# A change to a kernel

A Trainium2 kernel in raw Bass. Each change is traced through the code before it is run; then its result is given, and at the end why.

## The inputs

From the reference program:

~~~python
kernel_name = 'mk_dlrm_tower_d1_rec_r8_466c62'
~~~

The reference program's inputs, by name, type and shape:

~~~text
dense_ctx: float32 [512, 16]
ids: int32 [512, 32]
tbl_0: float32 [125000, 64]
tbl_1: float32 [125000, 64]
tbl_2: float32 [125000, 64]
tbl_3: float32 [1000, 64]
tbl_4: float32 [12500, 64]
tbl_5: float32 [12500, 64]
tbl_6: float32 [1250, 64]
tbl_7: float32 [12500, 64]
tbl_8: float32 [1250, 64]
tbl_9: float32 [1000, 64]
tbl_10: float32 [1000, 64]
tbl_11: float32 [1000, 64]
tbl_12: float32 [12500, 64]
tbl_13: float32 [1250, 64]
tbl_14: float32 [1250, 64]
tbl_15: float32 [1250, 64]
tbl_16: float32 [1000, 64]
tbl_17: float32 [12500, 64]
tbl_18: float32 [12500, 64]
tbl_19: float32 [12500, 64]
tbl_20: float32 [1250, 64]
tbl_21: float32 [1250, 64]
tbl_22: float32 [1250, 64]
tbl_23: float32 [1250, 64]
tbl_24: float32 [1000, 64]
tbl_25: float32 [1250, 64]
tbl_26: float32 [1250, 64]
tbl_27: float32 [1000, 64]
tbl_28: float32 [1000, 64]
tbl_29: float32 [1250, 64]
tbl_30: float32 [1250, 64]
tbl_31: float32 [1250, 64]
W_top1: float32 [208, 512]
b_top1: float32 [512]
W_top2: float32 [512, 256]
b_top2: float32 [256]
W_top3: float32 [256, 1]
L0_rec_w0: float32 [128, 1024]
L0_rec_b0: float32 [128]
L0_rec_w1: float32 [128, 2048]
L0_rec_b1: float32 [128]
~~~

## The kernel

This version passes the check below.

~~~python
from contextlib import ExitStack
import concourse.bass as bass
from concourse import mybir
import numpy as np
F32 = mybir.dt.float32
F32R = mybir.dt.float32r
I32 = mybir.dt.int32
ALU = mybir.AluOpType
ACT = mybir.ActivationFunctionType
AX_X = mybir.AxisListType.X
P = 128
B, F, D = 512, 32, 64
H = 64
NC = B // P
ND = 4
N = ND * P
G = NC * D // ND
GC = D // ND
T1, T2 = 4, 16
XROWS = 48
BAND = 2 * F + 3
SLOTS = 5
GA = 6
LOADS = 6
P_NAMES = ["P0", "P1"]
Q_NAMES = ["Q%d" % j for j in range(T2 // 2)]
FILLED = Q_NAMES[2:]
LAST = G - 1
MODES = {
    "A": dict(P0="V", P1="F", S="V", Q0="F", Q1="V", Q2="F", Q3="V", Q4="F", Q5="V", Q6="F", Q7="V"),
    "B": dict(P0="V", P1="P", S="V", Q0="P", Q1="V", Q2="P", Q3="P", Q4="V", Q5="P", Q6="F", Q7="P"),
}
V_LAG = 2
LEAD = 3
def mode(g, name):
    return MODES["A" if g < GA else "B"][name]
def pairs(g):
    return (P_NAMES if g < LAST else []) + (Q_NAMES if g >= 0 else [])
def events(kind, g):
    if kind in ("mult", "used"):
        return pairs(g)
    if kind == "hi":
        return [n for n in pairs(g) if mode(g, n) != "F"]
    if kind in ("lo_v", "lo_p"):
        return [n for n in pairs(g) if mode(g, n) == kind[-1].upper()]
    if kind in ("slo_v", "slo_p"):
        return ["S"] if g < LAST and mode(g, "S") == kind[-1].upper() else []
    if kind == "fill":
        return FILLED if g >= 0 else []
    raise ValueError(kind)
def back(g, name, by):
    at, rel = pairs(g).index(name) - by, 0
    while at < 0:
        rel -= 1
        if g + rel < -1:
            return None
        at += len(pairs(g + rel))
    return rel, pairs(g + rel)[at]
def slot(g, name):
    return (sum(len(pairs(i)) for i in range(-1, g)) + pairs(g).index(name)) % SLOTS
class Step:
    def __init__(self, g, reg=None, reg0=0):
        self.g, self.reg, self.reg0 = g, reg, reg0
    def affine(self, value, per):
        return value if self.reg is None else self.reg * (2 * per) + (value - per * self.reg0)
    def count(self, kind, rel=0, name=None):
        g = self.g + rel
        before = sum(len(events(kind, i)) for i in range(-1, g))
        own = events(kind, g)
        value = before + (len(own) if name is None else own.index(name) + 1)
        return self.affine(value, len(events(kind, self.g)))
    def nth(self, rel=0, per=1, off=0):
        return self.affine(per * (self.g + rel + 1) + off, per)
def need(eng, sem, value):
    if not isinstance(value, int) or value > 0:
        eng.wait_ge(sem, value)
def steps(eng, body):
    start, end = GA + 4, LAST - 1
    for g in range(start):
        body(Step(g))
    with eng.Fori(start // 2, end // 2) as turn:
        for u in range(2):
            body(Step(start + u, turn, start))
    for g in range(end, G):
        body(Step(g))
def view(t, offset, dims):
    whole = t[:]
    return bass.AP(tensor=whole.tensor, offset=offset, ap=[list(whole.ap[0])] + [list(d) for d in dims])
def dlrm_tower(nc, dense_ctx, ids, tables, W_top1, b_top1, W_top2, b_top2, W_top3, w0, b0, w1, b1,
               eye, band_const, out):
    with ExitStack() as ctx:
        def sb(name, shape, dt=F32):
            return ctx.enter_context(nc.sbuf_tensor(name, shape, dt))
        def sem(name):
            return ctx.enter_context(nc.semaphore(name))
        emb = sb("emb", [P, F, NC, D])
        idx = sb("idx", [P, NC, F], I32)
        wf = sb("wf", [P, T1 + T2, P])
        wh = sb("wh", [P, T1 + T2, P], F32R)
        wl = sb("wl", [P, T1 + T2, P], F32R)
        wSf = sb("wSf", [P, P])
        wS = sb("wS", [P, P], F32R)
        ident = sb("ident", [P, P])
        bandf = sb("bandf", [P, BAND])
        spread = sb("spread", [P, len(FILLED) * 2, P], F32R)
        bias0 = sb("bias0", [P, 1])
        bias1 = sb("bias1", [P, 1])
        xd = sb("xd", [P, 2, LOADS, N])
        xs = sb("xs", [P, 2, N], F32R)
        xf = sb("xf", [F, N])
        stage = sb("stage", [P, ND, 3, F])
        zf = sb("zf", [P, SLOTS, 2, N])
        zh = sb("zh", [P, SLOTS, 2, N], F32R)
        zl = sb("zl", [P, SLOTS, 2, N], F32R)
        zSf = sb("zSf", [P, N])
        zS = sb("zS", [P, 2, N], F32R)
        hid = sb("hid", [P, 2, N])
        dir1 = sb("dir1", [P, N])
        dir2 = sb("dir2", [P, 2, N])
        acc1 = sb("acc1", [P, NC, N])
        acc2 = sb("acc2", [P, NC, N])
        wt1a = sb("wt1a", [P, B])
        wt1b = sb("wt1b", [P, B])
        wt1c = sb("wt1c", [16, B])
        wt2 = sb("wt2", [P, 4, 256])
        wt3 = sb("wt3", [P, 2])
        bt1 = sb("bt1", [P, 4])
        bt2 = sb("bt2", [P, 2])
        dense = sb("dense", [P, NC, 16])
        denseT = sb("denseT", [16, B])
        xd_flat = xd[:].rearrange("p a t n -> p (a t n)")
        w0_twice = xd_flat[:, 0:2048]
        w0_ext = xd_flat[:, 2048:4096]
        w1_nat = xd_flat[:, 4096:6144]
        zf_flat = zf[:].rearrange("p a t n -> p (a t n)")
        w1_ext = zf_flat[:, 0:4096]
        sym = zf_flat[:, 4096:4096 + 512]
        sym16 = zf_flat[:, 4608:4608 + 128]
        acc2_flat = acc2[:].rearrange("p c n -> p (c n)")
        w1_rot = acc2_flat
        zsum1, zsum2 = zf_flat[:, 0:512], zf_flat[:, 512:1024]
        act1 = zf_flat[:, 1024:3072].rearrange("p (m n) -> p m n", m=4)
        act2 = zf_flat[:, 3072:4096].rearrange("p (m n) -> p m n", m=2)
        yrow = zf_flat[0:1, 4096:4608]
        px = ctx.enter_context(nc.psum_tensor("px", [P, 4, N], F32))
        py1 = ctx.enter_context(nc.psum_tensor("py1", [P, N], F32))
        py2 = ctx.enter_context(nc.psum_tensor("py2", [P, N], F32))
        pt = ctx.enter_context(nc.psum_tensor("pt", [P, ND, P], F32))
        pw = ctx.enter_context(nc.psum_tensor("pw", [P, N], F32))
        x_dram = nc.dram_tensor("x_dram", [2, XROWS, N], F32, kind="Internal").ap()
        ids_in = sem("ids_in")
        consts_in = sem("consts_in")
        cin_in = sem("cin_in")
        top_in = sem("top_in")
        gathered = [sem("gathered%d" % c) for c in range(NC)]
        zeroed = sem("zeroed")
        w_doubled = sem("w_doubled")
        w_turned = sem("w_turned")
        w_high = sem("w_high")
        w_low = sem("w_low")
        s_low = sem("s_low")
        stage_hi = sem("stage_hi")
        stage_lo = sem("stage_lo")
        turned = sem("turned")
        xf_ready = sem("xf_ready")
        xs_ready = sem("xs_ready")
        x_stored = sem("x_stored")
        x_loaded = [sem("x_loaded0"), sem("x_loaded1")]
        mult = sem("mult")
        hi = sem("hi")
        lo_v = sem("lo_v")
        lo_p = sem("lo_p")
        used = sem("used")
        fill = sem("fill")
        s_mult = sem("s_mult")
        s_hi = sem("s_hi")
        slo_v = sem("slo_v")
        slo_p = sem("slo_p")
        y1_ready = sem("y1_ready")
        hid_ready = sem("hid_ready")
        dir1_ready = sem("dir1_ready")
        dir2_ready = sem("dir2_ready")
        acc1_v, acc1_p = sem("acc1_v"), sem("acc1_p")
        acc2_v, acc2_p = sem("acc2_v"), sem("acc2_p")
        zsum_ready = sem("zsum_ready")
        dense_turned, dense_ready = sem("dense_turned"), sem("dense_ready")
        top_mm, top_act = sem("top_mm"), sem("top_act")
        y_ready, y_out = sem("y_ready"), sem("y_out")
        lo_sem = {"V": lo_v, "P": lo_p}
        lo_kind = {"V": "lo_v", "P": "lo_p"}
        def need_low(eng, st, rel, name):
            m = mode(st.g + rel, name)
            need(eng, lo_sem[m], st.count(lo_kind[m], rel, name))
        def need_s_low(eng, st, rel):
            if st.g + rel < -1:
                return
            if mode(st.g + rel, "S") == "V":
                need(eng, slo_v, st.count("slo_v", rel))
            else:
                need(eng, slo_p, st.count("slo_p", rel))
        def pair_tiles(name):
            t = 2 * int(name[1])
            return (t, t) if name[0] == "P" else (T1 + t, t)
        def need_acc1(eng, st, rel):
            if st.g + rel < GA:
                need(eng, acc1_v, st.nth(rel))
            else:
                need(eng, acc1_p, st.nth(rel, off=-GA))
        def need_acc2(eng, st, rel):
            if st.g + rel < GA:
                need(eng, acc2_v, st.nth(rel))
            else:
                need(eng, acc2_p, st.nth(rel, off=-GA))
        def chunk_sum(acc, st, rel):
            if st.reg is None:
                return acc[:, (st.g + rel) // GC, :]
            return acc[:, bass.ds(st.nth(rel - 1) // GC, 1), :].rearrange("p a n -> p (a n)")
        def add_dir2(eng, done, st, rel):
            eng.wait_ge(dir2_ready, st.nth(rel))
            s = chunk_sum(acc2, st, rel)
            if st.g + rel > 0:
                need_acc2(eng, st, rel - 1)
            eng.tensor_tensor(s, s, dir2[:, (st.g + rel) % 2, :], ALU.add).then_inc(done, 1)
        def add_dir1(eng, done, st):
            eng.wait_ge(dir1_ready, st.nth(1))
            s = chunk_sum(acc1, st, 0)
            if st.g > 0:
                need_acc1(eng, st, -1)
            eng.tensor_tensor(s, s, dir1[:], ALU.add).then_inc(done, 2)
        block = ctx.enter_context(nc.Block())
        @block.sync
        def _(sp):
            sp.dma_start(idx[:], ids.rearrange("(c p) f -> p c f", p=P)).then_inc(ids_in, 16)
            sp.dma_start(ident[:], eye).then_inc(consts_in, 16)
            sp.dma_start(bandf[:], band_const).then_inc(consts_in, 16)
            sp.dma_start(w0_twice[:, 0:1024], w0).then_inc(cin_in, 16)
            sp.dma_start(w0_twice[:, 1024:2048], w0).then_inc(cin_in, 16)
            sp.dma_start(w1_nat, w1).then_inc(cin_in, 16)
            sp.dma_start(bias0[:], b0.rearrange("(p a) -> p a", a=1)).then_inc(consts_in, 16)
            sp.dma_start(bias1[:], b1.rearrange("(p a) -> p a", a=1)).then_inc(consts_in, 16)
            for half in range(2):
                sp.dma_start(wt1a[H * half:H * half + H, :], W_top1[0:H, :]).then_inc(top_in, 16)
            sp.dma_start(wt1b[:], W_top1[H:H + P, :]).then_inc(top_in, 16)
            sp.dma_start(wt1c[:], W_top1[H + P:H + P + 16, :]).then_inc(top_in, 16)
            sp.dma_start(wt2[:], W_top2.rearrange("(k p) n -> p k n", p=P)).then_inc(top_in, 16)
            sp.dma_start(wt3[:], W_top3.rearrange("(k p) n -> p (k n)", p=P), allow_slow_non_contiguous=True).then_inc(top_in, 16)
            sp.dma_start(bt1[:], b_top1.rearrange("(k p) -> p k", p=P), allow_slow_non_contiguous=True).then_inc(top_in, 16)
            sp.dma_start(bt2[:], b_top2.rearrange("(k p) -> p k", p=P), allow_slow_non_contiguous=True).then_inc(top_in, 16)
            sp.dma_start(dense[:], dense_ctx.rearrange("(c p) n -> p c n", p=P)).then_inc(top_in, 16)
            def load_x(st, rel):
                s = (st.g + rel) % 2
                sp.wait_ge(xf_ready, st.nth(rel))
                sp.dma_start(x_dram[s, 0:F, :], xf[:]).then_inc(x_stored, 16)
                sp.dma_start(x_dram[s, F:XROWS, :], xf[0:XROWS - F, :]).then_inc(x_stored, 16)
                sp.wait_ge(x_stored, st.nth(rel, 32))
                src = x_dram[s]
                def rows(r, dj):
                    return bass.AP(tensor=src.tensor, offset=src.offset + r * N, ap=[[dj * N, 4], [N, F], [1, N]])
                tiles = [(4, rows(0, 0)), (5, rows(16, 0))] + [(t, rows(4 * t, 1)) for t in range(T1)]
                for t, ap in tiles:
                    sp.dma_start(xd[:, s, t, :], ap).then_inc(x_loaded[s], 16)
            sp.wait_ge(w_turned, 6)
            load_x(Step(0), 0)
            load_x(Step(1), 0)
            def step(st):
                if st.g + 2 < G:
                    load_x(st, 2)
            steps(sp, step)
            sp.wait_ge(y_ready, 1)
            sp.dma_start(out.rearrange("b a -> a b"), yrow).then_inc(y_out, 16)
            sp.wait_ge(y_out, 16)
        @block.gpsimd
        def _(pool):
            pool.wait_ge(ids_in, 16)
            for c in range(NC):
                for f in range(F):
                    pool.indirect_dma_start(
                        out=emb[:, f, c, :], out_offset=None, in_=tables[f],
                        in_offset=bass.IndirectOffsetOnAxis(ap=idx[:, c, f:f + 1], axis=0),
                    ).then_inc(gathered[c], 16)
            def low(st, rel, name):
                if mode(st.g + rel, name) != "P":
                    return
                s = slot(st.g + rel, name)
                pool.wait_ge(hi, st.count("hi", rel, name))
                pool.tensor_tensor(zl[:, s], zf[:, s], zh[:, s].bitcast(F32), ALU.subtract).then_inc(lo_p, 1)
            def step(st):
                if st.g < GA:
                    return
                for name in pairs(st.g):
                    low(st, 0, name)
                    if name == "P1" and mode(st.g, "S") == "P":
                        pool.wait_ge(s_hi, st.nth(1))
                        s = (st.g + 1) % 2
                        pool.tensor_tensor(zS[H:P, s], zSf[H:P], zS[H:P, s].bitcast(F32),
                                           ALU.subtract).then_inc(slo_p, 1)
                    if name == "Q2" and st.g > GA:
                        add_dir2(pool, acc2_p, st, -1)
                    if name == "Q6" and st.g % 2 == 0 and st.g < LAST:
                        add_dir1(pool, acc1_p, st)
            pool.wait_ge(acc1_v, GA)
            pool.wait_ge(acc2_v, GA)
            steps(pool, step)
            add_dir2(pool, acc2_p, Step(LAST), 0)
        @block.scalar
        def _(act):
            banks = [px[:, 0], px[:, 1], px[:, 2], px[:, 3], pw[:]]
            for b in range(5):
                act.wait_ge(w_turned, b + 1)
                dst = slice(4 * b, 4 * b + 4)
                act.activation(wh[:, dst].rearrange("p t n -> p (t n)"), banks[b], ACT.Copy).then_inc(w_high, 1)
                act.activation(wf[:, dst].rearrange("p t n -> p (t n)"), banks[b], ACT.Copy).then_inc(w_high, 1)
            act.wait_ge(w_turned, 6)
            act.activation(wS[:], pt[:, 0, :], ACT.Copy).then_inc(w_high, 1)
            act.activation(wSf[:], pt[:, 0, :], ACT.Copy).then_inc(w_high, 1)
            act.wait_ge(consts_in, 64)
            act.wait_ge(zeroed, 1)
            def stage_x(st, rel):
                if st.g + rel >= 1:
                    act.wait_ge(turned, st.nth(rel - 1))
                cols = emb[:].rearrange("p f c d -> p f (c d)")[:, :, bass.ds(st.nth(rel - 1, ND), ND)].rearrange("p f d -> p d f")
                act.activation(stage[:, :, 2, :], cols, ACT.Copy).then_inc(stage_hi, 1)
                act.activation(stage[:, :, 0, :].bitcast(F32R), cols, ACT.Copy).then_inc(stage_hi, 1)
            def copy_xf(st, rel):
                act.wait_ge(turned, st.nth(rel))
                if st.g + rel >= 1:
                    act.wait_ge(x_stored, st.nth(rel - 1, 32))
                act.activation(xf[:], pt[2 * F:3 * F].rearrange("p a n -> p (a n)"), ACT.Copy).then_inc(xf_ready, 1)
            def copy_xs(st, rel):
                if st.g + rel >= 2:
                    act.wait_ge(fill, st.count("fill", rel - 2))
                act.activation(xs[0:2 * F, (st.g + rel) % 2], pt[0:2 * F].rearrange("p a n -> p (a n)"),
                               ACT.Copy).then_inc(xs_ready, 1)
            def high(st, name):
                if mode(st.g, name) == "F":
                    return
                s = slot(st.g, name)
                act.wait_ge(mult, st.count("mult", 0, name))
                prev = back(st.g, name, SLOTS)
                if prev is not None:
                    act.wait_ge(used, st.count("used", *prev))
                act.activation(zh[:, s], zf[:, s], ACT.Copy).then_inc(hi, 1)
            def high_s(st):
                act.wait_ge(s_mult, st.nth(1))
                if st.g >= 1:
                    act.wait_ge(y1_ready, st.nth(-1))
                act.activation(zS[:, (st.g + 1) % 2], zSf[:], ACT.Copy).then_inc(s_hi, 1)
            def finish_1(st):
                s = (st.g + 1) % 2
                act.wait_ge(y1_ready, st.nth(1))
                if st.g >= 1:
                    act.wait_ge(mult, st.count("mult", -1, "Q7"))
                act.activation(hid[0:H, s], py1[0:H], ACT.Relu, bias=bias0[0:H]).then_inc(hid_ready, 1)
                act.activation(hid[H:P, s], py1[0:H], ACT.Relu, bias=bias0[0:H]).then_inc(hid_ready, 1)
                if s == 0 and st.g >= 1:
                    need_acc1(act, st, 0)
                act.activation(dir1[H * s:H * s + H], py1[H:P], ACT.Relu, bias=bias0[H:P]).then_inc(dir1_ready, 1)
            def finish_2(st, rel):
                act.wait_ge(used, st.count("used", rel, "Q7"))
                if st.g + rel >= 2:
                    need_acc2(act, st, rel - 2)
                act.activation(dir2[:, (st.g + rel) % 2], py2[:], ACT.Relu, bias=bias1[:]).then_inc(dir2_ready, 1)
            act.wait_ge(gathered[0], 16 * F)
            act.wait_ge(s_low, 3)
            for k in range(2):
                stage_x(Step(k), 0)
                copy_xf(Step(k), 0)
                copy_xs(Step(k), 0)
            start = Step(-1)
            for name in P_NAMES:
                high(start, name)
            high_s(start)
            finish_1(start)
            def step(st):
                if st.g == GA:
                    for c in range(1, NC):
                        act.wait_ge(gathered[c], 16 * F)
                for name in pairs(st.g):
                    high(st, name)
                    if name == "P1":
                        high_s(st)
                        if st.g + 2 < G:
                            stage_x(st, 2)
                    if name == "Q1" and st.g >= 1:
                        finish_2(st, -1)
                    if name == "Q4" and st.g < LAST:
                        finish_1(st)
                    if name == "Q6" and st.g + 2 < G:
                        copy_xf(st, 2)
                    if name == "Q7" and st.g + 2 < G:
                        copy_xs(st, 2)
            steps(act, step)
            finish_2(Step(LAST), 0)
            for m in range(4):
                act.wait_ge(top_mm, m + 1)
                act.activation(act1[:, m], px[:, m], ACT.Relu, bias=bt1[:, m:m + 1]).then_inc(top_act, 1)
            for m in range(2):
                act.wait_ge(top_mm, 4 + m + 1)
                act.activation(act2[:, m], (py1, py2)[m][:], ACT.Relu, bias=bt2[:, m:m + 1]).then_inc(top_act, 1)
            act.wait_ge(top_mm, 7)
            act.activation(yrow, pw[0:1, :], ACT.Copy).then_inc(y_ready, 1)
        @block.vector
        def _(dve):
            dve.memset(xs[2 * F:P].bitcast(F32), 0.0).then_inc(zeroed, 1)
            dve.memset(acc1[:], 0.0).then_inc(zeroed, 1)
            dve.wait_ge(cin_in, 48)
            dve.tensor_copy(w0_ext.rearrange("p (h a f) -> p h a f", a=2, f=F),
                            w0_twice[:, 0:1024].rearrange("p (h a f) -> p h a f", a=1, f=F)
                            .to_broadcast([P, F, 2, F])).then_inc(w_doubled, 1)
            dve.tensor_copy(w1_ext.rearrange("p (h a f) -> p h a f", a=2, f=F),
                            w1_nat.rearrange("p (h a f) -> p h a f", a=1, f=F)
                            .to_broadcast([P, H, 2, F])).then_inc(w_doubled, 1)
            dve.wait_ge(w_doubled, 2)
            straight = view(xd, 2048, [[1, 16], [2 * F + 1, F]])
            crossed = view(xd, 0, [[F, 16], [F + 1, F]])
            dve.tensor_tensor(sym.rearrange("p (r i) -> p r i", i=F), straight, crossed, ALU.add).then_inc(w_doubled, 1)
            dve.wait_ge(w_doubled, 3)
            dve.tensor_copy(sym[:, 0:F], view(xd, 2048, [[2 * F + 1, F]])).then_inc(w_doubled, 1)
            dve.tensor_copy(sym16.rearrange("p (j i) -> p j i", i=F),
                            view(xd, 2048 + 16, [[0, 4], [2 * F + 1, F]])).then_inc(w_doubled, 1)
            for odd in range(2):
                dve.tensor_copy(w1_rot[:, 1024 * odd:1024 * odd + 1024].rearrange("p (s u i) -> p s u i", u=2, i=F),
                                view(zf, odd, [[2, 16], [2 * F * F + 1, 2], [2 * F + 1, F]])).then_inc(w_doubled, 1)
            dve.wait_ge(consts_in, 64)
            t = 2 * int(FILLED[0][1])
            for dst, n, rot in ((0, 8 - t, 4 * t), (8 - t, 8, 1)):
                dve.tensor_copy(spread[:, dst:dst + n].rearrange("p t (j i) -> p t j i", i=F),
                                view(bandf, rot, [[4, n], [1, 4], [1, F]])).then_inc(w_doubled, 1)
            for b in range(5):
                dst = slice(4 * b, 4 * b + 4)
                dve.wait_ge(w_high, 2 * b + 2)
                dve.tensor_tensor(wl[:, dst], wf[:, dst], wh[:, dst].bitcast(F32), ALU.subtract).then_inc(w_low, 1)
            dve.wait_ge(w_high, 12)
            dve.tensor_tensor(wS[32:64], wSf[32:64], wS[32:64].bitcast(F32), ALU.subtract).then_inc(s_low, 1)
            dve.tensor_tensor(wS[96:128], wSf[96:128], wS[96:128].bitcast(F32), ALU.subtract).then_inc(s_low, 1)
            dve.wait_ge(top_in, 16 * 9)
            dve.wait_ge(s_low, 2)
            dve.wait_ge(dense_turned, 1)
            dve.tensor_copy(denseT[:], pt[0:16].rearrange("p a n -> p (a n)")).then_inc(s_low, 1)
            def stage_low(st, rel):
                dve.wait_ge(stage_hi, st.nth(rel, 2))
                dve.tensor_tensor(stage[:, :, 1, :], stage[:, :, 2, :], stage[:, :, 0, :],
                                  ALU.subtract).then_inc(stage_lo, 1)
            def slot_free(st, name):
                prev = back(st.g, name, SLOTS)
                if prev is None:
                    return
                if mode(st.g + prev[0], prev[1]) == "F":
                    dve.wait_ge(used, st.count("used", *prev))
                else:
                    need_low(dve, st, *prev)
            def products(st, name):
                s = slot(st.g, name)
                _, t = pair_tiles(name)
                slot_free(st, name)
                if name[0] == "P":
                    x = (st.g + 1) % 2
                    if name == "P0":
                        dve.wait_ge(x_loaded[x], st.nth(1, 8 * LOADS, 8 * LOADS * (1 - x)))
                    left, right = xd[:, x, t:t + 2, :], xd[:, x, 4:5, :]
                else:
                    if name == "Q0":
                        dve.wait_ge(hid_ready, st.nth(0, 2))
                    if name in FILLED:
                        dve.wait_ge(fill, st.count("fill", 0, name))
                        left = px[:, t % 4:t % 4 + 2, :]
                    else:
                        left = xd[:, st.g % 2, t:t + 2, :]
                    right = hid[:, st.g % 2:st.g % 2 + 1, :]
                dve.tensor_tensor(zf[:, s], left, right.to_broadcast([P, 2, N]), ALU.mult).then_inc(mult, 1)
            def products_s(st):
                x = (st.g + 1) % 2
                need_s_low(dve, st, -1)
                dve.tensor_tensor(zSf[:], xd[:, x, 5, :], xd[:, x, 4, :], ALU.mult).then_inc(s_mult, 1)
            def low(st, rel, name):
                if mode(st.g + rel, name) != "V":
                    return
                s = slot(st.g + rel, name)
                dve.wait_ge(hi, st.count("hi", rel, name))
                dve.tensor_tensor(zl[:, s], zf[:, s], zh[:, s].bitcast(F32), ALU.subtract).then_inc(lo_v, 1)
            def low_s(st):
                if mode(st.g, "S") == "V":
                    s = (st.g + 1) % 2
                    dve.wait_ge(s_hi, st.nth(1))
                    dve.tensor_tensor(zS[H:P, s], zSf[H:P], zS[H:P, s].bitcast(F32), ALU.subtract).then_inc(slo_v, 1)
            stage_low(Step(0), 0)
            stage_low(Step(1), 0)
            dve.wait_ge(w_turned, 6)
            dve.memset(acc2[:], 0.0).then_inc(zeroed, 1)
            dve.wait_ge(zeroed, 3)
            start = Step(-1)
            products(start, "P0")
            products(start, "P1")
            products_s(start)
            low_s(start)
            def step(st):
                for name in pairs(st.g):
                    products(st, name)
                    if name == "P1":
                        products_s(st)
                    behind = back(st.g, name, V_LAG)
                    if behind is not None:
                        low(st, *behind)
                    if name == "Q0" and st.g < LAST:
                        low_s(st)
                    if name == "Q1" and st.g + 2 < G:
                        stage_low(st, 2)
                    if name == "Q2" and 1 <= st.g <= GA:
                        add_dir2(dve, acc2_v, st, -1)
                    if name == "Q6" and st.g % 2 == 0 and st.g < GA:
                        add_dir1(dve, acc1_v, st)
            steps(dve, step)
            for name in pairs(LAST)[-V_LAG:]:
                low(Step(LAST), 0, name)
            dve.wait_ge(used, Step(LAST).count("used"))
            dve.wait_ge(acc1_p, G - GA)
            dve.tensor_reduce(zsum1.rearrange("p (c b) -> p c b", b=P),
                              acc1[:].rearrange("p c (d b) -> p c b d", d=ND), AX_X, ALU.add).then_inc(zsum_ready, 1)
            dve.wait_ge(acc2_p, G - GA)
            dve.tensor_reduce(zsum2.rearrange("p (c b) -> p c b", b=P),
                              acc2[:].rearrange("p c (d b) -> p c b d", d=ND), AX_X, ALU.add).then_inc(zsum_ready, 1)
        @block.tensor
        def _(pe):
            pe.wait_ge(consts_in, 64)
            pe.wait_ge(w_doubled, 9)
            banks = [px[:, 0], px[:, 1], px[:, 2], px[:, 3], pw[:]]
            for t in range(T1 + T2):
                src = sym[:, P * t:P * t + P] if t < T1 else w1_rot[:, P * (t - T1):P * (t - T1) + P]
                tr = pe.transpose(banks[t // 4][:, P * (t % 4):P * (t % 4) + P], src, ident[:])
                if t % 4 == 3:
                    tr.then_inc(w_turned, 1)
            pe.transpose(pt[:, 0, :], sym16, ident[:]).then_inc(w_turned, 1)
            pe.wait_ge(top_in, 16 * 9)
            pe.wait_ge(s_low, 2)
            for c in range(NC):
                tr = pe.transpose(pt[0:16, c, :], dense[:, c, :], ident[:])
            tr.then_inc(dense_turned, 1)
            def turn_x(st, rel):
                pe.wait_ge(stage_lo, st.nth(rel))
                if st.g + rel >= 1:
                    pe.wait_ge(xs_ready, st.nth(rel - 1))
                for d in range(ND):
                    tr = pe.transpose(pt[0:3 * F, d, :], stage[:, d].rearrange("p a f -> p (a f)"), ident[:])
                tr.then_inc(turned, 1)
            def fill_x(st, name):
                _, t = pair_tiles(name)
                if name == FILLED[0]:
                    pe.wait_ge(xs_ready, st.nth(0))
                if name in FILLED[:2]:
                    if st.g >= 1:
                        pe.wait_ge(mult, st.count("mult", -1, FILLED[FILLED.index(name) - 2]))
                else:
                    pe.wait_ge(mult, st.count("mult", 0, FILLED[FILLED.index(name) - 2]))
                for h in range(2):
                    mm = pe.matmul(px[:, (t + h) % 4, :], spread[:, t + h - 2 * int(FILLED[0][1])], xs[:, st.g % 2],
                                   start=True, stop=True)
                mm.then_inc(fill, 1)
            def layer(st, name):
                s = slot(st.g, name)
                w, _ = pair_tiles(name)
                bank = py1 if name[0] == "P" else py2
                first, last = name in ("P0", "Q0"), name == "Q7"
                if name == "P0" and st.g >= 0:
                    pe.wait_ge(dir1_ready, st.nth(0))
                if name == "Q0" and st.g >= 1:
                    pe.wait_ge(dir2_ready, st.nth(-1))
                if mode(st.g, name) == "F":
                    pe.wait_ge(mult, st.count("mult", 0, name))
                    for h in range(2):
                        mm = pe.matmul(bank[:], wf[:, w + h], zf[:, s, h], start=first and h == 0, stop=last and h == 1)
                else:
                    pe.wait_ge(hi, st.count("hi", 0, name))
                    for h in range(2):
                        pe.matmul(bank[:], wh[:, w + h], zh[:, s, h], start=first and h == 0, stop=False)
                        pe.matmul(bank[:], wl[:, w + h], zh[:, s, h], start=False, stop=False)
                    need_low(pe, st, 0, name)
                    for h in range(2):
                        mm = pe.matmul(bank[:], wh[:, w + h], zl[:, s, h], start=False, stop=last and h == 1)
                mm.then_inc(used, 1)
            def layer_s(st):
                need_s_low(pe, st, 0)
                pe.matmul(py1[:], wS[:], zS[:, (st.g + 1) % 2], start=False, stop=True).then_inc(y1_ready, 1)
            pe.wait_ge(zeroed, 2)
            pe.wait_ge(s_low, 3)
            turn_x(Step(0), 0)
            pe.wait_ge(xf_ready, 1)
            turn_x(Step(1), 0)
            pe.wait_ge(w_low, 5)
            start = Step(-1)
            layer(start, "P0")
            layer(start, "P1")
            layer_s(start)
            def step(st):
                names = pairs(st.g)
                order = (P_NAMES + Q_NAMES)
                for name in order:
                    at = order.index(name) + LEAD
                    if name == "P0":
                        for early in order[:at + 1]:
                            if early in FILLED:
                                fill_x(st, early)
                    elif at < len(order) and order[at] in FILLED:
                        fill_x(st, order[at])
                    if name in names:
                        layer(st, name)
                    if name == "P1" and st.g < LAST:
                        layer_s(st)
                    if name == "Q1" and st.g + 2 < G:
                        turn_x(st, 2)
            steps(pe, step)
            pe.wait_ge(zsum_ready, 2)
            for m in range(4):
                cols = slice(P * m, P * m + P)
                pe.matmul(px[:, m], wt1a[:, cols], zsum1, start=True, stop=False)
                pe.matmul(px[:, m], wt1b[:, cols], zsum2, start=False, stop=False)
                pe.matmul(px[:, m], wt1c[:, cols], denseT[:], start=False, stop=True).then_inc(top_mm, 1)
            for m in range(2):
                for k in range(4):
                    if m == 0:
                        pe.wait_ge(top_act, k + 1)
                    mm = pe.matmul((py1, py2)[m][:], wt2[:, k, P * m:P * m + P], act1[:, k], start=k == 0, stop=k == 3)
                mm.then_inc(top_mm, 1)
            for k in range(2):
                pe.wait_ge(top_act, 4 + k + 1)
                mm = pe.matmul(pw[0:1, :], wt3[:, k:k + 1], act2[:, k], start=k == 0, stop=k == 1)
            mm.then_inc(top_mm, 1)
_SMALL = ["W_top1", "b_top1", "W_top2", "b_top2", "W_top3", "L0_rec_w0", "L0_rec_b0", "L0_rec_w1", "L0_rec_b1"]
_INS = ["dense_ctx", "ids"] + ["tbl_%d" % f for f in range(F)] + _SMALL
def kernel(**inputs):
    import concourse.bacc as _bacc
    from concourse.bass_utils import run_bass_kernel_spmd as _run
    nc = _bacc.Bacc("TRN2", target_bir_lowering=False, num_devices=1)
    arrays, args = {}, {}
    given = {name: np.ascontiguousarray(inputs[name]) for name in _INS}
    given["eye"] = np.eye(P, dtype=np.float32)
    row, col = np.arange(P)[:, None], np.arange(BAND)[None, :]
    given["band"] = ((row < 2 * F) & (row % F == col % F)).astype(np.float32)
    for name, a in given.items():
        arrays["in_" + name] = a
        args[name] = nc.dram_tensor("in_" + name, a.shape, mybir.dt.from_np(a.dtype), kind="ExternalInput").ap()
    out = nc.dram_tensor("out_0", (B, 1), F32, kind="ExternalOutput").ap()
    dlrm_tower(nc, args["dense_ctx"], args["ids"], [args["tbl_%d" % f] for f in range(F)],
               *[args[name] for name in _SMALL], args["eye"], args["band"], out)
    r = _run(nc, [arrays], core_ids=[0])
    return r.results[0]["out_0"]
~~~

## The check

Each version is built for the chip and then run in the instruction-level simulator with its race detector on. The run must end, and the outputs must be finite and agree with the reference within bounds. A version can fail by a data race, a semaphore race, a deadlock, NaN or inf, wrong values, a read of memory that it has not written, or a refusal by the build. The simulator fills memory that was never written with NaN and refuses most reads of bytes that still belong to an earlier tile.

## Change 1, to the kernel above

~~~diff
--- before.py
+++ after.py
@@ -31,6 +31,7 @@
     "B": dict(P0="V", P1="P", S="V", Q0="P", Q1="V", Q2="P", Q3="P", Q4="V", Q5="P", Q6="F", Q7="P"),
 }
 V_LAG = 2
+XF_AFTER, TURN_AFTER = "Q5", "Q1"
 LEAD = 3
 def mode(g, name):
     return MODES["A" if g < GA else "B"][name]
@@ -75,7 +76,7 @@
     if not isinstance(value, int) or value > 0:
         eng.wait_ge(sem, value)
 def steps(eng, body):
-    start, end = GA + 4, LAST - 1
+    start, end = GA + 4, LAST - 3
     for g in range(start):
         body(Step(g))
     with eng.Fori(start // 2, end // 2) as turn:
@@ -145,8 +146,8 @@
         px = ctx.enter_context(nc.psum_tensor("px", [P, 4, N], F32))
         py1 = ctx.enter_context(nc.psum_tensor("py1", [P, N], F32))
         py2 = ctx.enter_context(nc.psum_tensor("py2", [P, N], F32))
-        pt = ctx.enter_context(nc.psum_tensor("pt", [P, ND, P], F32))
-        pw = ctx.enter_context(nc.psum_tensor("pw", [P, N], F32))
+        pt = ctx.enter_context(nc.psum_tensor("pt", [P, 2, ND, P], F32))
+        pw = pt[:, 1].rearrange("p a n -> p (a n)")
         x_dram = nc.dram_tensor("x_dram", [2, XROWS, N], F32, kind="Internal").ap()
         ids_in = sem("ids_in")
         consts_in = sem("consts_in")
@@ -247,24 +248,33 @@
             sp.dma_start(bt1[:], b_top1.rearrange("(k p) -> p k", p=P), allow_slow_non_contiguous=True).then_inc(top_in, 16)
             sp.dma_start(bt2[:], b_top2.rearrange("(k p) -> p k", p=P), allow_slow_non_contiguous=True).then_inc(top_in, 16)
             sp.dma_start(dense[:], dense_ctx.rearrange("(c p) n -> p c n", p=P)).then_inc(top_in, 16)
-            def load_x(st, rel):
+            def store_x(st, rel):
                 s = (st.g + rel) % 2
                 sp.wait_ge(xf_ready, st.nth(rel))
                 sp.dma_start(x_dram[s, 0:F, :], xf[:]).then_inc(x_stored, 16)
                 sp.dma_start(x_dram[s, F:XROWS, :], xf[0:XROWS - F, :]).then_inc(x_stored, 16)
-                sp.wait_ge(x_stored, st.nth(rel, 32))
+            def load_x(st, rel):
+                s = (st.g + rel) % 2
                 src = x_dram[s]
                 def rows(r, dj):
                     return bass.AP(tensor=src.tensor, offset=src.offset + r * N, ap=[[dj * N, 4], [N, F], [1, N]])
-                tiles = [(4, rows(0, 0)), (5, rows(16, 0))] + [(t, rows(4 * t, 1)) for t in range(T1)]
-                for t, ap in tiles:
-                    sp.dma_start(xd[:, s, t, :], ap).then_inc(x_loaded[s], 16)
+                sp.wait_ge(x_stored, st.nth(rel, 32))
+                sp.dma_start(xd[:, s, 4, :], rows(0, 0)).then_inc(x_loaded[s], 16)
+                sp.dma_start(xd[:, s, 5, :], rows(16, 0)).then_inc(x_loaded[s], 16)
+                if st.g + rel >= 2:
+                    sp.wait_ge(mult, st.count("mult", rel - 2, "Q1"))
+                for t in range(T1):
+                    sp.dma_start(xd[:, s, t, :], rows(4 * t, 1)).then_inc(x_loaded[s], 16)
             sp.wait_ge(w_turned, 6)
-            load_x(Step(0), 0)
-            load_x(Step(1), 0)
+            for k in range(3):
+                store_x(Step(k), 0)
+                if k < 2:
+                    load_x(Step(k), 0)
             def step(st):
                 if st.g + 2 < G:
                     load_x(st, 2)
+                if st.g + 3 < G:
+                    store_x(st, 3)
             steps(sp, step)
             sp.wait_ge(y_ready, 1)
             sp.dma_start(out.rearrange("b a -> a b"), yrow).then_inc(y_out, 16)
@@ -304,15 +314,15 @@
             add_dir2(pool, acc2_p, Step(LAST), 0)
         @block.scalar
         def _(act):
-            banks = [px[:, 0], px[:, 1], px[:, 2], px[:, 3], pw[:]]
+            banks = [px[:, 0], px[:, 1], px[:, 2], px[:, 3], pw]
             for b in range(5):
                 act.wait_ge(w_turned, b + 1)
                 dst = slice(4 * b, 4 * b + 4)
                 act.activation(wh[:, dst].rearrange("p t n -> p (t n)"), banks[b], ACT.Copy).then_inc(w_high, 1)
                 act.activation(wf[:, dst].rearrange("p t n -> p (t n)"), banks[b], ACT.Copy).then_inc(w_high, 1)
             act.wait_ge(w_turned, 6)
-            act.activation(wS[:], pt[:, 0, :], ACT.Copy).then_inc(w_high, 1)
-            act.activation(wSf[:], pt[:, 0, :], ACT.Copy).then_inc(w_high, 1)
+            act.activation(wS[:], pt[:, 0, 0], ACT.Copy).then_inc(w_high, 1)
+            act.activation(wSf[:], pt[:, 0, 0], ACT.Copy).then_inc(w_high, 1)
             act.wait_ge(consts_in, 64)
             act.wait_ge(zeroed, 1)
             def stage_x(st, rel):
@@ -325,11 +335,11 @@
                 act.wait_ge(turned, st.nth(rel))
                 if st.g + rel >= 1:
                     act.wait_ge(x_stored, st.nth(rel - 1, 32))
-                act.activation(xf[:], pt[2 * F:3 * F].rearrange("p a n -> p (a n)"), ACT.Copy).then_inc(xf_ready, 1)
+                act.activation(xf[:], pt[2 * F:3 * F, (st.g + rel) % 2].rearrange("p a n -> p (a n)"), ACT.Copy).then_inc(xf_ready, 1)
             def copy_xs(st, rel):
                 if st.g + rel >= 2:
                     act.wait_ge(fill, st.count("fill", rel - 2))
-                act.activation(xs[0:2 * F, (st.g + rel) % 2], pt[0:2 * F].rearrange("p a n -> p (a n)"),
+                act.activation(xs[0:2 * F, (st.g + rel) % 2], pt[0:2 * F, (st.g + rel) % 2].rearrange("p a n -> p (a n)"),
                                ACT.Copy).then_inc(xs_ready, 1)
             def high(st, name):
                 if mode(st.g, name) == "F":
@@ -362,10 +372,11 @@
                 act.activation(dir2[:, (st.g + rel) % 2], py2[:], ACT.Relu, bias=bias1[:]).then_inc(dir2_ready, 1)
             act.wait_ge(gathered[0], 16 * F)
             act.wait_ge(s_low, 3)
-            for k in range(2):
+            for k in range(3):
                 stage_x(Step(k), 0)
                 copy_xf(Step(k), 0)
-                copy_xs(Step(k), 0)
+                if k < 2:
+                    copy_xs(Step(k), 0)
             start = Step(-1)
             for name in P_NAMES:
                 high(start, name)
@@ -375,18 +386,18 @@
                 if st.g == GA:
                     for c in range(1, NC):
                         act.wait_ge(gathered[c], 16 * F)
+                if st.g + 3 < G:
+                    stage_x(st, 3)
                 for name in pairs(st.g):
                     high(st, name)
                     if name == "P1":
                         high_s(st)
-                        if st.g + 2 < G:
-                            stage_x(st, 2)
                     if name == "Q1" and st.g >= 1:
                         finish_2(st, -1)
                     if name == "Q4" and st.g < LAST:
                         finish_1(st)
-                    if name == "Q6" and st.g + 2 < G:
-                        copy_xf(st, 2)
+                    if name == XF_AFTER and st.g + 3 < G:
+                        copy_xf(st, 3)
                     if name == "Q7" and st.g + 2 < G:
                         copy_xs(st, 2)
             steps(act, step)
@@ -398,7 +409,7 @@
                 act.wait_ge(top_mm, 4 + m + 1)
                 act.activation(act2[:, m], (py1, py2)[m][:], ACT.Relu, bias=bt2[:, m:m + 1]).then_inc(top_act, 1)
             act.wait_ge(top_mm, 7)
-            act.activation(yrow, pw[0:1, :], ACT.Copy).then_inc(y_ready, 1)
+            act.activation(yrow, pw[0:1], ACT.Copy).then_inc(y_ready, 1)
         @block.vector
         def _(dve):
             dve.memset(xs[2 * F:P].bitcast(F32), 0.0).then_inc(zeroed, 1)
@@ -436,7 +447,7 @@
             dve.wait_ge(top_in, 16 * 9)
             dve.wait_ge(s_low, 2)
             dve.wait_ge(dense_turned, 1)
-            dve.tensor_copy(denseT[:], pt[0:16].rearrange("p a n -> p (a n)")).then_inc(s_low, 1)
+            dve.tensor_copy(denseT[:], pt[0:16, 0].rearrange("p a n -> p (a n)")).then_inc(s_low, 1)
             def stage_low(st, rel):
                 dve.wait_ge(stage_hi, st.nth(rel, 2))
                 dve.tensor_tensor(stage[:, :, 1, :], stage[:, :, 2, :], stage[:, :, 0, :],
@@ -483,8 +494,8 @@
                     s = (st.g + 1) % 2
                     dve.wait_ge(s_hi, st.nth(1))
                     dve.tensor_tensor(zS[H:P, s], zSf[H:P], zS[H:P, s].bitcast(F32), ALU.subtract).then_inc(slo_v, 1)
-            stage_low(Step(0), 0)
-            stage_low(Step(1), 0)
+            for k in range(3):
+                stage_low(Step(k), 0)
             dve.wait_ge(w_turned, 6)
             dve.memset(acc2[:], 0.0).then_inc(zeroed, 1)
             dve.wait_ge(zeroed, 3)
@@ -503,8 +514,8 @@
                         low(st, *behind)
                     if name == "Q0" and st.g < LAST:
                         low_s(st)
-                    if name == "Q1" and st.g + 2 < G:
-                        stage_low(st, 2)
+                    if name == "Q0" and st.g + 3 < G:
+                        stage_low(st, 3)
                     if name == "Q2" and 1 <= st.g <= GA:
                         add_dir2(dve, acc2_v, st, -1)
                     if name == "Q6" and st.g % 2 == 0 and st.g < GA:
@@ -523,24 +534,24 @@
         def _(pe):
             pe.wait_ge(consts_in, 64)
             pe.wait_ge(w_doubled, 9)
-            banks = [px[:, 0], px[:, 1], px[:, 2], px[:, 3], pw[:]]
+            banks = [px[:, 0], px[:, 1], px[:, 2], px[:, 3], pw]
             for t in range(T1 + T2):
                 src = sym[:, P * t:P * t + P] if t < T1 else w1_rot[:, P * (t - T1):P * (t - T1) + P]
                 tr = pe.transpose(banks[t // 4][:, P * (t % 4):P * (t % 4) + P], src, ident[:])
                 if t % 4 == 3:
                     tr.then_inc(w_turned, 1)
-            pe.transpose(pt[:, 0, :], sym16, ident[:]).then_inc(w_turned, 1)
+            pe.transpose(pt[:, 0, 0], sym16, ident[:]).then_inc(w_turned, 1)
             pe.wait_ge(top_in, 16 * 9)
             pe.wait_ge(s_low, 2)
             for c in range(NC):
-                tr = pe.transpose(pt[0:16, c, :], dense[:, c, :], ident[:])
+                tr = pe.transpose(pt[0:16, 0, c], dense[:, c, :], ident[:])
             tr.then_inc(dense_turned, 1)
             def turn_x(st, rel):
                 pe.wait_ge(stage_lo, st.nth(rel))
-                if st.g + rel >= 1:
-                    pe.wait_ge(xs_ready, st.nth(rel - 1))
+                if st.g + rel >= 2:
+                    pe.wait_ge(xs_ready, st.nth(rel - 2))
                 for d in range(ND):
-                    tr = pe.transpose(pt[0:3 * F, d, :], stage[:, d].rearrange("p a f -> p (a f)"), ident[:])
+                    tr = pe.transpose(pt[0:3 * F, (st.g + rel) % 2, d], stage[:, d].rearrange("p a f -> p (a f)"), ident[:])
                 tr.then_inc(turned, 1)
             def fill_x(st, name):
                 _, t = pair_tiles(name)
@@ -582,10 +593,9 @@
                 pe.matmul(py1[:], wS[:], zS[:, (st.g + 1) % 2], start=False, stop=True).then_inc(y1_ready, 1)
             pe.wait_ge(zeroed, 2)
             pe.wait_ge(s_low, 3)
-            turn_x(Step(0), 0)
-            pe.wait_ge(xf_ready, 1)
-            turn_x(Step(1), 0)
             pe.wait_ge(w_low, 5)
+            for k in range(3):
+                turn_x(Step(k), 0)
             start = Step(-1)
             layer(start, "P0")
             layer(start, "P1")
@@ -605,8 +615,8 @@
                         layer(st, name)
                     if name == "P1" and st.g < LAST:
                         layer_s(st)
-                    if name == "Q1" and st.g + 2 < G:
-                        turn_x(st, 2)
+                    if name == TURN_AFTER and st.g + 3 < G:
+                        turn_x(st, 3)
             steps(pe, step)
             pe.wait_ge(zsum_ready, 2)
             for m in range(4):
@@ -622,7 +632,7 @@
                 mm.then_inc(top_mm, 1)
             for k in range(2):
                 pe.wait_ge(top_act, 4 + k + 1)
-                mm = pe.matmul(pw[0:1, :], wt3[:, k:k + 1], act2[:, k], start=k == 0, stop=k == 1)
+                mm = pe.matmul(pw[0:1], wt3[:, k:k + 1], act2[:, k], start=k == 0, stop=k == 1)
             mm.then_inc(top_mm, 1)
 _SMALL = ["W_top1", "b_top1", "W_top2", "b_top2", "W_top3", "L0_rec_w0", "L0_rec_b0", "L0_rec_w1", "L0_rec_b1"]
 _INS = ["dense_ctx", "ids"] + ["tbl_%d" % f for f in range(F)] + _SMALL
~~~

### Trace

1. Hunks in diff order.
- `XF_AFTER`, `TURN_AFTER`: new constants.
- `steps`: `end` goes from 62 to 60.
- `pt` becomes `[P, 2, ND, P]`; `pw` becomes a view of `pt[:, 1]`.
- SP: `load_x` is split into `store_x` and `load_x`. Tiles 4 and 5 load first, then a `mult` wait, then tiles 0..3. The prologue stores 0, 1, 2 and loads 0, 1; a step loads g+2 and stores g+3 (`x_dram`, `xd`, `x_stored`, `x_loaded`).
- ACT: `pw`/`pt` indices; prologue stages three groups; `stage_x(st, 3)` at step start; `copy_xf(st, 3)` after Q5.
- DVE: `denseT` index; three `stage_low`; `stage_low(st, 3)` at Q0.
- PE: `turn_x` waits on `xs_ready` of rel-2 and writes bank (g+rel)%2; the `xf_ready` wait is gone; the `w_low` wait moves up; three turns in the prologue; `turn_x(st, 3)` after Q1.
- Last matmul and last copy use `pw[0:1]`.

2. Loop bounds. G = 64, LAST = 63, start = 10, end = 60, so `turn` runs 5..29 and g covers 10..59. The guard `st.g + 3 < G` is true inside; the largest real group is 62. Unrolled g=60 handles 63; g=61 skips. Register form: reg*2*per + value - per*10 is right at turn=5. Each step has 10 pairs, so slots repeat. Closed.

3. PSUM. `pt` is 2*4*128*4 = 4096 B, two banks; px 4, py1 1, py2 1 give 8 in total, as before. `pt[:, 0, 0]` is [128,128], `pt[0:3 * F, i, d]` is [96,128] and `pt[2 * F:3 * F, i]` starts at partition 64; ACT and PE may use PSUM. Could `turn_x(1)` overwrite `pw` while ACT copies the last weight bank? `pe.wait_ge(w_low, 5)` now precedes it; DVE's fifth low waits `w_high` 10, which follows both reads. Closed. The final `pw` matmul waits `top_act`, long after group 63's copies. Closed.

4. Reuse of `pt` banks. At step g, `turn_x(g+3)` writes bank (g+1)%2 and waits `xs_ready` g+2, which is `copy_xs(g+1)`. `copy_xf(g+1)` is earlier on ACT, whose queue the Trainium skill calls strict FIFO. In the prologue `turn_x(2)` waits `xs_ready` 1, after `copy_xf(0)`. The other readers use the other bank. Closed.

5. `stage` is single. `stage_x(g+3)` waits `turned` g+3, so `turn_x(g+2)` has read it, and that turn followed `stage_low(g+2)`. Embedding columns: step 5 stages group 8, inside chunk 0 (groups 0..15); at step 6 the `gathered` waits come before `stage_x`. Closed.

6. Deadlock? ACT at the start of step g needs PE's turn at step g-1 after Q1, which needs `stage_low` at DVE's Q0 of g-1, which needs ACT's start of g-1. ACT's Q5 of g needs `turned` g+4 (PE after Q1 of g) and `x_stored` 32(g+3), issued by SP in step g-1 once DVE has made Q1 of g-1. In the prologue, `copy_xf(2)` needs `turned` 3 and `x_stored` 64, both reachable. No cycle.

7. Store against load in DRAM, middle trip g=20. `store_x(23)` writes `x_dram[1]`, last read by `load_x(21)`. It waits `xf_ready` 24, set after ACT's Q5 of step 20, which follows `mult` of that step; DVE's P0 there waited for `x_loaded[1]` of group 21. Ordered.

8. The same question in the prologue. `store_x(2)` writes `x_dram[0]`, read by the six DMAs of `load_x(0)`. It waits `xf_ready` 3, which is `copy_xf(2)`. That waits `turned` 3 and `x_stored` 64 only. It runs before ACT's first `high`, so no `mult` and no `x_loaded` wait is behind it. Both DMAs come from SP, but the Trainium skill (DMA: Bandwidth & Descriptors) says that nothing orders DMAs across the 16 engines and that the completion semaphore is the ordering available. The loads and stores are shaped differently (four blocks of 32 rows against 32 rows). This pair is unordered.

9. Load into `xd`, middle trip g=20. `load_x(22)` writes `xd[:, 0, 4]` and `xd[:, 0, 5]` with only `x_stored` 32*23 behind it. `copy_xf(22)` ran in ACT step 19 after `high` of Q5, so DVE had finished P0, P1 and S of step 19, the readers of tiles 4 and 5. Tiles 0..3 are also read by Q0 and Q1 of step 20, and `mult` counted to Q1 of step 20 covers those. Ordered.

10. First trip g=0: `load_x(2)` writes `xd[:, 0, 4]` after `sp.wait_ge(x_stored, 96)`. That follows `store_x(2)`, hence `copy_xf(2)`, now in ACT's prologue. The readers of the old bytes are `products(start, "P0")`, `products(start, "P1")` and `products_s(start)`, with x = 0: right operand `xd[:, 0, 4:5]`, and `xd[:, 0, 5]` for S. Is there a path from them to SP? The chain behind `xf_ready` 3 reaches `stage_low(Step(2), 0)` on DVE, which comes before those products in program order. ACT's `high(start, ...)` comes after `copy_xf(2)`. The new `mult` wait guards only tiles 0..3 and stands after the two DMAs. No path exists. The earlier code had it, because `copy_xf(2)` ran at Q6 of step 0.

11. Is it also a semaphore matter? DVE's first P0 waits `x_loaded[0]` 96, six loads of 16. The two early DMAs of `load_x(2)` increment the same semaphore with nothing ordering them after that wait, so other increments could meet it. On a usual schedule `load_x(0)` was issued much earlier and DVE passes the wait near the time when `store_x(2)` is still travelling to DRAM; the overlapping bytes are then the plain symptom.

12. Remaining places. `x_stored` counts: the load of g+2 waits 32(g+3) before store g+3 is issued, so they stay exact. The single `xf` is guarded by `x_stored` of the previous group. At step 0, `store_x(3)` follows ACT's Q5 of step 0, behind the `x_loaded[1]` wait; ordered.

13. Weighing. The faults lie only in the start-up, where the third group is prepared before any product. First met is `store_x(2)` over `x_dram[0]` against `load_x(0)`; next, and independent of any queue order, are the tile 4 and 5 DMAs of `load_x(2)` against DVE's first products. The semaphore overlap on `x_loaded[0]` ranks behind these. Banks, bounds and progress close. The expected report is a data race.

Verdict before the run: it fails with a data race (chance of passing: 6 in 100).

### Result

The version failed with a data race.

~~~text
RaceCondition: Single-core race (core 0)
WRITE(xd) without proper synchronization with prior op READ(xd) which is DVE instruction #25, but this WRITE is only synchronized with DVE instructions through #22. The current op is SDMA packets on HWDGE queue of SP (qSPDynamicHW) engines 0,1,2,3 (#35 on engine 0).
Prior Instruction I-1728 : DVE TensorTensor out=[dt.float32@zf_set+1024:[[5120, 128], [1, 1024]]] in=[dt.float32@xd_set+1024:[[6144, 128], [1, 1024]], dt.float32@xd_set+2048:[[6144, 128], [0, 2], [1, 512]]] op=AluOpType.mult  update:S[mult]++1
Current Instruction I-94 :  SP DMACopy wait:S[x_stored]>=96 out=[dt.float32@xd_set+2048:[[6144, 128], [1, 1], [1, 512]]] in=[dt.float32@x_dram_set:[[0, 4], [512, 32], [1, 512]]] queue=qSPDynamicHW mode=Copy oob_is_err=True cce_op=AluOpType.bypass single_packet=False ant_dge_precooked=False  update:S[x_loaded0]+=16
~~~

## Trying a fix

Step 10 found this. The SP write at `xd_set+2048`, behind `x_stored` 96, is `load_x(2)` filling tile 4; DVE #25 is a start product, and the write is ordered only through #22. Waiting for `s_mult` 1 before `store_x(2)` also orders step 8's pair.

~~~diff
--- before.py
+++ after.py
@@ -268,4 +268,5 @@
             sp.wait_ge(w_turned, 6)
             for k in range(3):
+                need(sp, s_mult, k - 1)
                 store_x(Step(k), 0)
                 if k < 2:
~~~

Only k = 2 waits, for count 1. `products_s(start)` follows both start products and DVE's wait for `x_loaded[0]` 96, so `xd`, `x_dram[0]` and the semaphore are ordered. Those products need groups 0 staged and loaded and `stage_low` of group 2, none behind `store_x(2)`, so no cycle appears. Later steps have Q5's `mult` behind `xf_ready`. A second, hidden fault in the three-group start-up is the main remaining risk. Chance of passing: 88 in 100.

The patched version passed the check.

The pass confirms that the `s_mult` wait cures the race on `xd`. It adds more order than needed: "also orders step 8's pair" names a pair that ring order and `x_stored` 64 ordered already. Holding `store_x(2)` gives up its overlap with the first products; a wait after that store would do. No cycle or hidden fault appeared in the check; the patched version was not run on a chip.

## Why change 1 failed

The rule that decides the case: a DMA write must be ordered after the engine reads of the bytes it replaces, and only a wait or an explicit drain that leads back to those reads gives that order. It comes from the check's race detector. In the passing kernel `copy_xf(2)` at Q6 of step 0 gave that protection to group 2, because ACT's `high` calls before it wait for later products.

On a chip nothing else holds the DMA back, and the Trainium skill gives engines and DMA separate SBUF ports, so group 2's rows could replace group 0's during the read. Whether timing exposes that is not run.

The trace in hindsight. The verdict was right, and step 10 decided it, down to the tile 4 DMA and the start products.

Step 8 is false: "This pair is unordered". `load_x(1)` makes SP wait `x_stored` 64 before `store_x(2)`, and that count includes `store_x(1)`, issued after `load_x(0)` on the same queue. Within one ring a later write comes after an earlier read. The loads use engines 0 to 3; the stores of 32 and 16 rows use all 16, so each load's ring is covered. The patched version orders the pair a second time.

Step 11 need not hold on a chip: "other increments could meet it". By the strongly ordered semaphore writes in the Trainium skill (DMA: Bandwidth & Descriptors), `x_loaded0` has its 96 before `x_stored` reaches 64. There the increments of `load_x(2)` come after the ones that the wait counted.

Step 13 is false: "First met is `store_x(2)` over `x_dram[0]`". SP issues that store before the tile 4 DMA, yet the check stopped at the tile 4 DMA.

To carry over. When a prefetch chain is moved one group earlier into a prologue, recheck each wait that protected a buffer only by its place behind consumer work, for the first group that reuses the buffer.
